# A change to a kernel

A Trainium2 kernel in raw Bass. Each change is traced through the code before it is run; then its result is given, and at the end why.

## The inputs

From the reference program:

~~~python
kernel_name = 'mk_gnn_resnorm_d2_gnn_r8_a479c0'
~~~

The reference program's inputs, by name, type and shape:

~~~text
x: float32 [1024, 768]
src: int32 [16384]
dst: int32 [16384]
L0_gnn_W1: float32 [768, 6144]
L0_gnn_a_src1: float32 [8, 768]
L0_gnn_a_dst1: float32 [8, 768]
L0_gnn_b1: float32 [6144]
L0_gnn_W2: float32 [6144, 768]
L0_gnn_a_src2: float32 [1, 768]
L0_gnn_a_dst2: float32 [1, 768]
L0_gnn_b2: float32 [768]
L1_gnn_W1: float32 [768, 768]
L1_gnn_b1: float32 [768]
L1_gnn_W2: float32 [768, 768]
L1_gnn_b2: float32 [768]
~~~

## The kernel

This version passes the check below. Parts that the changes do not touch are left out, as marked.

~~~python
import concourse.bass as bass
from concourse import mybir
from contextlib import ExitStack
F32 = mybir.dt.float32
F32R = mybir.dt.float32r
BF16 = mybir.dt.bfloat16
F16 = mybir.dt.float16
I16 = mybir.dt.int16
I32 = mybir.dt.int32
ALU = mybir.AluOpType
ACT = mybir.ActivationFunctionType
AX = mybir.AxisListType
P = 128
N = 1024
NB = N // P
D = 768
FB = D // P
HC = D // 2
H = 8
E = 16384
ET = E // P
HALF = N // 2
# ... lines 23 to 32 left out
def split_products(nc, out, stationary, moving, first, last, grouped=True):
# ... lines 34 to 37 left out
def gnn_resnorm(nc, x, src, dst, gat_w1, gat_a_src1, gat_a_dst1, gat_b1, gat_w2, gat_a_src2, gat_a_dst2, gat_b2,
                gcn_w1, gcn_b1, gcn_w2, gcn_b2, out):
    ctx = ExitStack()
    def sem(name):
        return nc.alloc_semaphore(name=name)
    with ctx:
# ... lines 44 to 53 left out
        ident = sb("ident", [P, P], F32)
# ... lines 55 to 65 left out
        psum = ctx.enter_context(nc.psum_tensor("psum", [P, 8 * 512], F32))
        banks = [psum[:, 512 * i:512 * (i + 1)] for i in range(8)]
# ... lines 68 to 75 left out
        def put(name, offset, shape, dt):
            size = 2 if dt in (BF16, F16, I16) else 4
            for n in shape[1:]:
                size *= n
            assert FREE + offset + size <= SBUF_TO, name
            return nc.alloc_sbuf_tensor_at(name, shape, dt, offset=FREE + offset)
# ... lines 82 to 89 left out
WD = 64
NW = N // WD
TG = 8
FIRM = 8
SLOTS = FIRM + 2
EP = ET // 2
U = 2 * H
def graph_and_layers(nc, sem, put, psum, banks, t):
    countT, ident, ones, ones_r = t["countT"], t["ident"], t["ones"], t["ones_r"]
# ... lines 99 to 104 left out
    xTh = put("xTh", 0, [P, FB, N], F32R)
    xTl = put("xTl", 24576, [P, FB, N], F32R)
# ... lines 107 to 114 left out
    a_bc = [put(f"a_bc{i}", 157696 + 4096 * i, [P, 2, CW], F32) for i in range(2)]
    staged = [put(f"staged{i}", 165888 + 2048 * i, [P, NB, P], BF16) for i in range(2)]
# ... lines 117 to 130 stand in the diff
    pair_i = put("pair_i", early + 11264, [NW, P], I32)
    win_i = put("win_i", early + 11776, [P, NW], I32)
# ... lines 133 to 140 stand in the diff
    win_f = put("win_f", late + 3200, [P, NW], F32)
    lane = put("lane", late + 3264, [P, NB * WD], F16)
    zero_b = put("zero_b", late + 4288, [P, 512], BF16)
    span = put("span", late + 5312, [P, 2], F32)
    range_f = put("range_f", late + 5344, [NW, 4], F32)
    range_i = put("range_i", late + 5376, [NW, 2], I32)
# ... lines 147 to 203 left out
    edges_in, rows_ready, const_g, const_v, const_c = (sem(n) for n in ("edges_in", "rows_ready", "const_g", "const_v", "const_c"))
    x_in = [sem(f"x_in{i}") for i in range(2)]
    key_int, key_made, keyT_full, low_out, key_out = (sem(n) for n in ("key_int", "key_made", "keyT_full", "low_out", "key_out"))
    span_done, touch_full, range_done = sem("span_done"), sem("touch_full"), sem("range_done")
# ... lines 208 to 214 stand in the diff
    staged_done, staged_turned, deg_sum, mask_done = sem("staged_done"), sem("staged_turned"), sem("deg_sum"), sem("mask_done")
    mask_out = [sem(f"mask_out{i}") for i in range(2)]
# ... lines 217 to 223 left out
    logit_sum, logitT_full, logitT_done, logits_out = (sem(n) for n in ("logit_sum", "logitT_full", "logitT_done", "logits_out"))
# ... lines 225 to 243 left out
    conv_sync, conv_gpsimd, conv_scalar, conv_vector, conv_tensor = graph_convolution(
        nc, put, banks, t, list(hot_ready + hot_free), agg_full, x1_normed, x1_out, sx_hi, sx_lo, bank_free, c_hi, c_loops)
# ... lines 246 to 257 left out
              [(NB - 2, 0), (NB - 1, 0), (NB - 2, 1), (NB - 1, 1)]
    def logits2_by(b, k):
# ... lines 260 to 272 stand in the diff
        if q % 3 == 1:
            return [(2 * (q // 3), 1, 0, CW // 2), (2 * (q // 3) + 1, 0, CW // 2, CW)]
# ... lines 275 to 281 left out
    def saved_steps(engine, g):
        q = ((g + 1) * P - 1) // CW
# ... lines 284 to 292 stand in the diff
            def load_weights(q):
                sp.dma_start(wr[q % 2][:, :, :], gat_w1[:, q * CW:(q + 1) * CW].rearrange("(f p) c -> p f c", p=P)).then_inc(w_in[q % 2], 16)
            def load_vectors(q):
                for k, name in enumerate(("gat_a_src1", "gat_a_dst1")):
# ... lines 297 to 300 left out
            def load_row(v):
                h = v % H
                sp.dma_start(row_bc[:, :], logits_d[h * NB:(h + 1) * NB, :].rearrange("b p -> (b p)").partition_broadcast(P)).then_inc(row_in, 16)
            def save_exponents(v):
                sp.wait_ge(expo_step, 4 * v + 4)
                if v >= 1:
                    sp.wait_ge(expo_in, 16 * v)
                sp.dma_start(expo_d.rearrange("k p -> p k"), expo[:, :, :].rearrange("p k c -> p (k c)"), allow_slow_non_contiguous=True).then_inc(expo_saved, 16)
            def spread_exponents(v):
                sp.wait_ge(expo_saved, 16 * (v + 1))
                if v >= 1:
                    sp.wait_ge(e_done, NB * v)
                sp.dma_start(expo_bc[:, :, :].rearrange("p k n -> p (k n)"), expo_d.rearrange("k p -> (k p)").partition_broadcast(P)).then_inc(expo_in, 16)
            def save_logits(m):
                sp.wait_ge(logitT_done, m + 1)
                sp.dma_start(logits_d[2 * NB * m:2 * NB * (m + 1), :], logitT[:, :]).then_inc(logits_out, 16)
# ... lines 317 to 321 left out
            def load_second(g):
                if g >= 3:
                    sp.wait_ge(w2_lo, g - 2)
                h, k = (g // FB) % H, g % FB
# ... lines 326 to 341 stand in the diff
                    n = q * NB + b
# ... lines 343 to 345 left out
                    if q < QN - 2 and b == 0:
# ... lines 347 to 350 left out
                        load_weights(q + 2)
# ... lines 352 to 358 left out
                    if n == STEPS - 1:
                        spread_exponents(1)
# ... lines 361 to 363 left out
                    if (q, b - 1) in MASK_AT:
# ... lines 365 to 388 stand in the diff
                load_second(g)
            for u in range(U):
                w = u + 2
                if u == U - 1:
# ... lines 393 to 398 left out
                    for i, name in enumerate(("gat_a_src2", "gat_a_dst2")):
                        sp.dma_start(a2_bc[:, i, :], t[name].rearrange("a c -> (a c)").partition_broadcast(P)).then_inc(a2_in, 16)
                for k in range(FB):
# ... lines 402 to 427 left out
                    if k == (0 if u % H else 2) and w < U:
                        save_exponents(w)
                        if w + 1 < U:
                            if u == 0:
                                save_logits(3)
                                sp.wait_ge(logits_out, 64)
# ... lines 434 to 457 left out
        def _(pool):
            nc.gpsimd.iota(lane_i[:, :], pattern=[[1, NB * WD]], base=0, channel_multiplier=0).then_inc(const_g, 1)
            nc.gpsimd.iota(pair_i[:, :], pattern=[[1, EP], [0, 2]], base=0, channel_multiplier=0).then_inc(const_g, 1)
            nc.gpsimd.iota(win_i[:, :], pattern=[[WD, NW]], base=0, channel_multiplier=0).then_inc(const_g, 1)
            nc.gpsimd.memset(ident[:, :], 0.0).then_inc(const_g, 1)
            pool.wait_ge(const_g, 4)
# ... lines 464 to 475 stand in the diff
                i = (q + 1) % 2
                for f in range(FB):
                    pool.wait_ge(w_hi, FB * (q + 1) + f + 1)
                    nc.gpsimd.tensor_tensor(wl[i][:, f, :], wr[i][:, f, :], wh[i][:, f, :].bitcast(F32), ALU.subtract).then_inc(w_lo, 1)
# ... lines 480 to 489 left out
        def _(act):
            def weights_high(q, f):
                act.wait_ge(w_in[q % 2], 16 * (q // 2 + 1))
                nc.scalar.copy(wh[q % 2][:, f, :], wr[q % 2][:, f, :]).then_inc(w_hi, 1)
# ... lines 494 to 524 stand in the diff
                    act.wait_ge(h_saved[n % 4], 16 * (n // 4))
                nc.scalar.copy(st[n % 4][:, :, 0, :], banks[n % 6][:, :].rearrange("p (g c) -> p g c", g=4)).then_inc(main_hi, 1)
# ... lines 527 to 534 left out
            def weight_high(v, i):
# ... lines 536 to 538 left out
                elif i == 0 and v >= 2:
                    act.wait_ge(a_full, (v - 1) * FB)
                nc.scalar.copy(ph[v % 2][:, i, :], pf[:, i % 2, :]).then_inc(p_hi, 1)
            for q in range(QN):
                for b in range(NB):
# ... lines 544 to 547 left out
                        exponentials(0, b)
# ... lines 549 to 557 stand in the diff
                        act.wait_ge(staged_turned, m + 1)
                        act.wait_ge(const_c, 3)
                        if m >= HNB + 2:
                            act.wait_ge(mask_out[m % 2], 16 * (m // 2))
# ... lines 562 to 571 stand in the diff
            def second_high(g):
# ... lines 573 to 575 left out
                elif g >= 3:
                    act.wait_ge(c_used, g - 2)
                nc.scalar.copy(w2h[:, g % 3, :], w2r[:, g % 3, :]).then_inc(w2_hi, 1)
# ... lines 579 to 590 left out
            def leave_direct(c):
                nc.scalar.copy(rows[c // 2][:, c % 2, 0:CW], direct(c)[:, :]).then_inc(rows_out, 1)
# ... lines 593 to 597 left out
            def leave_rest(i):
                act.wait_ge(rows_turned, 1)
                nc.scalar.copy(rows[i][:, :, CW:D], banks[1 + 3 * i][:, :].rearrange("p (c f) -> p c f", c=2)).then_inc(rows_out, 1)
# ... lines 601 to 722 left out
            for half in range(2):
                for i in range(NB + 1):
                    if i < NB:
                        if half == 1 and i == 0:
                            for k in range(2):
                                act.wait_ge(expo2_full, 3 + k)
                                nc.scalar.copy(expo_row[:, k, :], banks[7 - k][:, :]).then_inc(row_out, 1)
# ... lines 730 to 735 left out
                    if i >= 1:
# ... lines 737 to 739 left out
                        nc.scalar.copy(p2h[half][:, i - 1, :], pfb[:, (i - 1) % 2, :]).then_inc(p_hi, 1)
# ... lines 741 to 749 left out
        def _(dve):
            nc.vector.memset(zero_b[:, :], 0.0).then_inc(hot_free[0], SLOTS)
            nc.vector.memset(ones[:, :], 1.0).then_inc(const_c, 1)
            dve.wait_ge(const_c, 1)
            nc.vector.tensor_copy(ones_r[:, :], ones[:, :]).then_inc(hot_free[1], SLOTS)
            nc.vector.memset(unlinked[:, :], -NOT_LINKED).then_inc(const_c, 1)
            nc.vector.memset(minus_one[:, :], -1.0).then_inc(const_c, 1)
            dve.wait_ge(const_g, 3)
            nc.vector.tensor_copy(lane[:, :], lane_i[:, :]).then_inc(const_v, 1)
            nc.vector.tensor_copy(upto[:, :], pair_i[:, :]).then_inc(const_v, 1)
            nc.vector.tensor_copy(win_f[:, :], win_i[:, :]).then_inc(const_v, 1)
            dve.wait_ge(const_v, 3)
# ... lines 762 to 769 stand in the diff
            nc.vector.tensor_scalar(parts_i[:, 0, 1, :], edge_i[:, 0, :], 7, 6, ALU.logical_shift_right, ALU.logical_shift_left).then_inc(key_int, 1)
            nc.vector.tensor_scalar(parts_i[:, 1, 0, :], edge_i[:, 1, :], WD - 1, None, ALU.bitwise_and).then_inc(key_int, 1)
            dve.wait_ge(key_int, 1)
            nc.vector.tensor_copy(key_f[:, 1, :], parts_i[:, 1, 1, :]).then_inc(key_made, 1)
# ... lines 774 to 776 left out
            nc.vector.tensor_tensor(key_f[:, 0, :], parts_i[:, 0, 0, :], parts_i[:, 1, 0, :], ALU.add).then_inc(key_made, 1)
# ... lines 778 to 780 left out
            nc.vector.tensor_scalar(touch[:, 0, :], win_f[:, :], span[:, 0:1], float(-WD), ALU.subtract, ALU.is_gt).then_inc(span_done, 1)
            nc.vector.tensor_scalar(touch[:, 1, :], win_f[:, :], span[:, 1:2], None, ALU.is_le).then_inc(span_done, 1)
            dve.wait_ge(span_done, 4)
            nc.vector.tensor_tensor(touch[:, 0, :], touch[:, 0, :], touch[:, 1, :], ALU.mult).then_inc(span_done, 1)
            dve.wait_ge(keyT_full, 2)
            nc.vector.tensor_copy(keyT[:, 0:P], banks[6][:, 0:P]).then_inc(low_out, 1)
            dve.wait_ge(touch_full, 1)
            dve.wait_ge(const_v, 5)
            nc.vector.tensor_tensor(touchT[:, 0, :], banks[7][0:NW, 0:P], upto_end[0:NW, :], ALU.mult).then_inc(range_done, 1)
            nc.vector.tensor_tensor(touchT[:, 1, :], banks[7][0:NW, 0:P], upto[0:NW, :], ALU.mult).then_inc(range_done, 1)
# ... lines 791 to 794 left out
            nc.vector.tensor_scalar(range_f[:, 0:1], range_f[:, 0:1], FIRM / 2 + 1.0, -1.0, ALU.max, ALU.mult).then_inc(range_done, 1)
            dve.wait_ge(range_done, 5)
            nc.vector.tensor_scalar(range_f[:, 2:3], range_f[:, 0:1], float(EP), None, ALU.add).then_inc(range_done, 1)
            dve.wait_ge(range_done, 6)
            nc.vector.tensor_scalar(range_f[:, 3:4], range_f[:, 1:2], range_f[:, 2:3], FIRM / 2 + 1.0, ALU.subtract, ALU.max).then_inc(range_done, 1)
            dve.wait_ge(range_done, 7)
# ... lines 801 to 834 stand in the diff
                    dve.wait_ge(a_in[q % 2], 32 * (q // 2 + 1))
                dve.wait_ge(main_hi, n + 1)
                s = parts_before[n]
                for h, part, lo, hi in segments(q):
                    for k in range(2):
                        if s >= 2:
                            dve.wait_ge(part_sum, s - 1)
                        nc.vector.tensor_tensor_reduce(out=junk[:, s % 2, 0:hi - lo], in0=banks[n % 6][:, lo:hi], in1=a_bc[q % 2][:, k, lo:hi], scale=1.0,
                                                       scalar=0.0, op0=ALU.mult, op1=ALU.add,
                                                       accum_out=logit_parts[:, b, h, k, part:part + 1]).then_inc(part_sum, 1)
                        s += 1
            def logits_of(m):
                dve.wait_ge(part_sum, parts_before[3 * (m + 1) * NB])
                hs = slice(2 * m, 2 * m + 2)
# ... lines 849 to 852 left out
                nc.vector.tensor_scalar(src_logit02[:, hs, :], src_logit[:, hs, :], SLOPE, None, ALU.mult).then_inc(logit_sum, 1)
            def logits_turned(m, bank):
                dve.wait_ge(logitT_full, m + 1)
                if m >= 1:
                    dve.wait_ge(logits_out, 16 * m)
                nc.vector.tensor_copy(logitT[:, :], bank[0:2 * NB, 0:P]).then_inc(logitT_done, 1)
# ... lines 859 to 881 left out
            def weights(v, i):
# ... lines 883 to 890 left out
                nc.vector.scalar_tensor_tensor(out=pf[:, i % 2, :], in0=e1[:, i % 2, :], scalar=1.0,
                                               in1=countT[:, i, half * HALF:(half + 1) * HALF], op0=ALU.min, op1=ALU.mult).then_inc(p_full, 1)
            def weight_low(v, i):
                dve.wait_ge(p_hi, v * NB + i + 1)
                nc.vector.tensor_tensor(pl[v % 2][:, i, :], pf[:, i % 2, :], ph[v % 2][:, i, :].bitcast(F32), ALU.subtract).then_inc(p_lo, 1)
# ... lines 896 to 906 left out
            def sum_low(v):
                dve.wait_ge(sum_hi, v + 1)
                nc.vector.tensor_tensor(psum_l[:, :], psum_rows[:, :], psum_h[:, :].bitcast(F32), ALU.subtract).then_inc(sum_lo, 1)
            def second_low(g):
                dve.wait_ge(w2_hi, g + 1)
                nc.vector.tensor_tensor(w2l[:, g % 3, :], w2r[:, g % 3, :], w2h[:, g % 3, :].bitcast(F32), ALU.subtract).then_inc(w2_lo, 1)
            def inverse(v, bank):
# ... lines 914 to 916 left out
                nc.vector.reciprocal(rden[:, :], bank[:, :]).then_inc(rden_done, 1)
            for q in range(QN):
                for b in range(NB):
                    n = q * NB + b
                    logit_parts_of(q, b)
                    nc.vector.tensor_tensor(st[n % 4][:, :, 1, :], banks[n % 6][:, :].rearrange("p (g c) -> p g c", g=4),
# ... lines 923 to 944 stand in the diff
                        v = EXPONENTS_AT.index((q, b))
# ... lines 946 to 961 left out
            def average(g):
# ... lines 963 to 967 left out
                nc.vector.tensor_tensor(mean[:, g % 2, :], banks[6 + g % 2][:, :], rden[:, :], ALU.mult).then_inc(a_out, 1)
# ... lines 969 to 972 left out
            def head_low(g):
                dve.wait_ge(h_hi, g + 1)
                nc.vector.scalar_tensor_tensor(out=hl[:, g % 3, :], in0=he[:, g % 2, :], scalar=1.0, in1=hh[:, g % 3, :].bitcast(F32),
                                               op0=ALU.subtract, op1=ALU.subtract).then_inc(h_lo, 1)
# ... lines 977 to 1260 left out
            for c in range(HNB):
                loops_high(nc, ch, countT, ident, 0, c).then_inc(c_loops, 1)
# ... lines 1263 to 1272 left out
        def _(pe):
            pe.wait_ge(const_g, 5)
            for i in (1, 0):
                pe.wait_ge(key_made, 2 - i)
                nc.tensor.transpose(banks[6 - i][:, 0:P], key_f[:, i, :], ident[:, :]).then_inc(keyT_full, 1)
            pe.wait_ge(span_done, 5)
            nc.tensor.transpose(banks[7][0:NW, 0:P], touch[:, 0, :], ident[:, :]).then_inc(touch_full, 1)
            pe.wait_ge(rows_ready, 64)
            K = H * FB
            nc.tensor.transpose(banks[4][:, 0:K], rows_in[:, :], ident[0:K, 0:K])
            for i in range(3):
                last = nc.tensor.transpose(banks[4][:, 256 + i * FB:256 + (i + 1) * FB], small_in[:, i, :], ident[0:FB, 0:FB])
            last.then_inc(cols_full, 1)
            def turn_x(g):
# ... lines 1287 to 1343 stand in the diff
                    pe.wait_ge(w_lo, FB * q)
# ... lines 1345 to 1351 stand in the diff
                    if n == 0:
                        for part in (xTh, xTl):
                            for f in range(FB):
                                nc.tensor.matmul(banks[0][:, :], part[:, f, bs], wh[0][:, f, :], start=(part is xTh and f == 0), stop=False)
                        for f in range(FB):
                            pe.wait_ge(w0_lo, f + 1)
                            last = nc.tensor.matmul(banks[0][:, :], xTh[:, f, bs], wl[0][:, f, :], start=False, stop=(f == FB - 1))
                    for f in range(FB) if n else ():
# ... lines 1360 to 1389 stand in the diff
                g = u * FB + k
                pe.wait_ge(hc_in[g % 3], 16 * (g // 3 + 1))
                if g == 0:
                    pe.wait_ge(logitT_done, 3)
                elif g == 1:
                    pe.wait_ge(dinvT_done, 1)
                elif k == 0:
# ... lines 1397 to 1406 left out
            def project_turned(u, k):
# ... lines 1408 to 1410 left out
                first, final = u % H == 0 and k == 0, u % H == H - 1 and k == FB - 1
                if first and u:
                    pe.wait_ge(rows_out, 10)
                for j in range(2):
                    fs = slice(CW + j * P, CW + (j + 1) * P)
                    last = split_products(nc, banks[1 + 3 * j][:, :], (w2h[:, g % 3, fs], w2l[:, g % 3, fs]), (hh[:, g % 3, :], hl[:, g % 3, :]),
                                          first, final, grouped=False)
                if final:
                    last.then_inc(turn_full, 1)
            def project_direct(u, k, blocks):
                g = u * FB + k
                first, final = u % H == 0 and k == 0, u % H == H - 1 and k == FB - 1
                for c in blocks:
                    bs = slice(c * P, (c + 1) * P)
                    last = split_products(nc, direct(c)[:, :], (hh[:, g % 3, bs], hl[:, g % 3, bs]), (w2h[:, g % 3, 0:CW], w2l[:, g % 3, 0:CW]),
                                          first, final, grouped=False)
# ... lines 1427 to 1574 left out
def graph_convolution(nc, put, banks, t, spare, x1_agg, x1_normed, x1_out, sx_hi, sx_lo, bank_free, ch_hi, ch_loops):
    countT, ident, dinv, gcn_bias1 = t["countT"], t["ident"], t["dinv"], t["gcn_bias1"]
# ... lines 1577 to 1648 left out
    def gpsimd(pool):
# ... lines 1650 to 1652 left out
        for i in range(NB):
            count = rows[:, i % HNB, 0:HALF]
# ... lines 1655 to 1679 left out
        for half in range(2):
# ... lines 1681 to 1725 left out
        for half in range(2):
# ... lines 1727 to 1806 left out
    def tensor(pe, many):
        pe.wait_ge(ch_hi, NB)
        pe.wait_ge(ch_loops, HNB)
        for group in ((0, 1, 2, 3), (4, 5)):
# ... lines 1811 to 1826 left out
            for f in group:
                nc.tensor.matmul(banks[f][:, :], xl[:, NB - 1, f * P:(f + 1) * P], ch[:, NB - 1, :], start=False, stop=True,
                                 skip_group_check=True).then_inc(y_full, 1)
        for half in range(2):
# ... lines 1831 to 1833 left out
            for f in range(FB) if half else ():
                bank = banks[f % 2]
# ... lines 1836 to 1931 left out
~~~

## The check

Each version is built for the chip and then run in the instruction-level simulator with its race detector on. The run must end, and the outputs must be finite and agree with the reference within bounds. A version can fail by a data race, a semaphore race, a deadlock, NaN or inf, wrong values, a read of memory that it has not written, or a refusal by the build. The simulator fills memory that was never written with NaN and refuses most reads of bytes that still belong to an earlier tile. The race detector takes semaphore waits and drains, with what follows from them, as order. Queue order serves between TensorE's matmuls and transposes, except in the row-tile case below; on another engine it does not order a compute instruction's write after an earlier compute instruction's read, whatever the distance. It also counts as data races, when nothing orders them, two engines on one PSUM bank and 32-partition quadrant, reads included; two matmuls from different row tiles of one tiling mode into one bank and quadrant; and two Pool instructions in which different Q7 cores both read or both write the same 16 partitions, the cores being counted from each operand's start partition. A wait on an engine's compute instruction covers its earlier compute instructions. Most reads of SBUF or PSUM bytes last written under another tensor's name are refused, padding included.

## Change 1, to the kernel above

~~~diff
--- before.py
+++ after.py
@@ -117,14 +117,14 @@
     lane_sums = put("lane_sums", 169984, [P, N], F32)
     ident_b = put("ident_b", 179200, [P, P], BF16)
     mask_late = put("mask_late", 174080, [P, 2, N], BF16)
-    hot_low = put("hot_low", 86016, [P, 2 * ET * P], BF16)
-    xr = put("xr", 118784, [P, NB, D], F32)
-    hot_key = [put("hot_key0", 143360, [P, SLOTS, NB * WD], BF16), put("hot_key1", 165888, [P, SLOTS, NB * WD], BF16)]
+    hot_key = [put("hot_key0", 86016, [P, SLOTS, NB * WD], BF16), put("hot_key1", 165888, [P, SLOTS, NB * WD], BF16)]
+    hot_low = [put("hot_low0", 96256, [P, P, SLOTS], BF16), put("hot_low1", 176128, [P, P, SLOTS], BF16)]
+    xr = put("xr", 102400, [P, NB, D], F32)
     early = 24576
     edge_i = put("edge_i", early, [P, 2, P], I32)
     parts_i = put("parts_i", early + 1024, [P, 2, 2, P], I32)
     lanes = put("lanes", 180224, [P, P, TG], I16)
-    key16 = put("key16", 182272, [P, P], I16)
+    key16 = put("key16", 182272, [P, 2 * P], I16)
     rows_in = put("rows_in", early + 7168, [H * FB, P], F32)
     small_in = put("small_in", early + 7680, [FB, 3, P], F32)
     lane_i = put("lane_i", early + 9216, [P, NB * WD], I32)
@@ -133,8 +133,7 @@
     touchT = put("touchT", early + 12288, [NW, 2, P], F32)
     late = 184320
     key_f = put("key_f", late, [P, 2, P], F32)
-    neg_ident = put("neg_ident", 177152, [P, P], F32R)
-    keyT = put("keyT", late + 5408, [P, 2 * P], F32)
+    keyT = put("keyT", 182784, [P, 2 * P], F32)
     upto = put("upto", late + 2048, [NW, P], F32)
     upto_end = put("upto_end", late + 2560, [NW, P], F32)
     touch = put("touch", late + 3072, [P, 2, NW], F32)
@@ -208,7 +207,6 @@
     low_hot, lanes_made = sem("low_hot"), sem("lanes_made")
     hot_ready = [sem(f"hot_ready{w}") for w in range(NW)]
     hot_free = [sem(f"hot_free{w}") for w in range(NW)]
-    x_less = sem("x_less")
     count_full, count_out = sem("count_full"), sem("count_out")
     cols_full, cols_done = sem("cols_full"), sem("cols_done")
     x_turned, x_hi, x_lo = sem("x_turned"), sem("x_hi"), sem("x_lo")
@@ -260,13 +258,19 @@
         return LOGITS2.index((b, k)) + 1
     STEPS = QN * NB
     XG = 2 * FB
-    XA = 4
-    BLOCK_AT = {(b // 2, 1 + 4 * (b % 2)): b for b in range(NB)}
-    MASK_AT = {(b // 2, 3 + 4 * (b % 2)): b for b in range(NB)}
-    LOGITS_AT = {3 * m + 4: m for m in range(3)}
-    SUMS_AT = [(1, 2), (1, 6), (2, 2), (2, 6)]
+    X_AFTER = {0: range(FB, FB + 4), 1: range(FB + 4, XG)}
+    HOT_A = {2 * w + 1: w for w in range(NW)}
+    HOT_B = {2 * w + 2: w for w in range(NW)}
+    COUNT_AFTER = {2 * w + 4: w for w in range(NW)}
+    QM = 5
+    BLOCK_AT = {(QM + b // 2, 1 + 4 * (b % 2)): b for b in range(NB)}
+    MASK_AT = {(QM + b // 2, 3 + 4 * (b % 2)): b for b in range(NB)}
+    TURN_AT = {(4, 4): 0, (9, 2): 1, (10, 4): 2}
+    TURNED_AT = {(4, 5): 0, (9, 3): 1, (10, 6): 2}
+    SAVE_AT = {(4, 7): 0, (9, 5): 1, (11, 0): 2}
+    SUMS_AT = [(5, 2), (5, 6), (6, 2), (6, 6)]
     DEG_PARTS = len(SUMS_AT)
-    EXPONENTS_AT = [(5, 4), (6, 4), (9, 4)]
+    EXPONENTS_AT = [(7, 1), (8, 1), (10, 5)]
     def segments(q):
         if q % 3 == 0:
             return [(2 * (q // 3), 0, 0, CW)]
@@ -284,9 +288,9 @@
         for i in range(4):
             engine.wait_ge(h_saved[i], 16 * (2 * q + 2))
     def x_bank(g):
-        return banks[g % 4]
-    def count_bank(j):
-        return banks[4 + j % 4]
+        return banks[g if g < FB else (6, 7, 4, 5, 6, 7)[g - FB]]
+    def count_bank(w):
+        return banks[6 + w % 2]
     with nc.Block() as block:
         @block.sync
         def _(sp):
@@ -326,16 +330,12 @@
                 sp.dma_start(w2r[:, g % 3, :], gat_w2[h * D + k * P:h * D + (k + 1) * P, :]).then_inc(w2_in[g % 3], 16)
             sp.dma_start(edge_i[:, 0, :], t["src"].rearrange("(t p) -> t p", p=P)).then_inc(edges_in, 16)
             sp.dma_start(edge_i[:, 1, :], t["dst"].rearrange("(t p) -> t p", p=P)).then_inc(edges_in, 16)
-            sp.dma_start(rows_in[:, :], t["gat_b1"].rearrange("(k p) -> k p", p=P)).then_inc(rows_ready, 16)
-            for i, name in enumerate(("gat_a_src2", "gat_a_dst2")):
-                sp.dma_start(small_in[:, i, :], t[name].rearrange("a (k p) -> (a k) p", p=P)).then_inc(rows_ready, 16)
-            sp.dma_start(small_in[:, 2, :], t["gcn_b1"].rearrange("(k p) -> k p", p=P)).then_inc(rows_ready, 16)
             for i in range(2):
                 sp.dma_start(xr[:, i * HNB:(i + 1) * HNB, :], x[i * HALF:(i + 1) * HALF, :].rearrange("(b p) f -> p b f", p=P)).then_inc(x_in[i], 16)
-            load_weights(0)
+                if i == 0:
+                    load_weights(0)
             load_vectors(0)
             load_vectors(1)
-            sp.wait_ge(x_turned, XG)
             load_weights(1)
             for q in range(QN):
                 for b in range(NB):
@@ -365,24 +365,25 @@
                         save_mask(MASK_AT[(q, b - 1)])
                     if b == 0 and (q - 1, NB - 1) in MASK_AT:
                         save_mask(MASK_AT[(q - 1, NB - 1)])
-                    if q in LOGITS_AT and b == 5:
-                        save_logits(LOGITS_AT[q])
-                    if (q, b) == (5, 0):
+                    if (q, b) in SAVE_AT:
+                        save_logits(SAVE_AT[(q, b)])
+                    if (q, b) == (5, 1):
+                        sp.wait_ge(count_out, NW)
                         sp.wait_ge(logits_out, 16)
                         load_row(0)
-                    if (q, b) == (5, 3):
+                    if (q, b) == (7, 4):
+                        save_exponents(0)
+                        load_row(1)
+                    if (q, b) == (7, 7):
+                        spread_exponents(0)
+                    if (q, b) == (8, 4):
+                        save_exponents(1)
+                    if (q, b) == (10, 0):
+                        sp.wait_ge(logits_out, 32)
+                        load_row(2)
+                    if (q, b) == (10, 4):
                         sp.wait_ge(dinvT_done, 1)
                         sp.dma_start(dinv_d, dinvT[:, :]).then_inc(dinv_out, 16)
-                    if (q, b) == (5, 6):
-                        save_exponents(0)
-                        load_row(1)
-                    if (q, b) == (6, 3):
-                        spread_exponents(0)
-                    if (q, b) == (6, 6):
-                        save_exponents(1)
-                    if (q, b) == (8, 0):
-                        sp.wait_ge(logits_out, 32)
-                        load_row(2)
             for i in range(4):
                 sp.wait_ge(h_saved[i], 16 * STEPS // 4)
             for g in range(3):
@@ -464,12 +465,13 @@
             nc.gpsimd.affine_select(out=ident[:, :], in_=ident[:, :], compare_op=ALU.not_equal, fill=1.0, base=0,
                                     pattern=[[-1, P]], channel_multiplier=1).then_inc(const_g, 1)
             nc.gpsimd.iota(lanes[:, :, :], pattern=[[1, P], [0, TG]], base=0, channel_multiplier=0).then_inc(lanes_made, 1)
-            pool.wait_ge(count_out, NW)
-            for done in hot_ready + hot_free:
-                pool.sem_clear(done)
             for q in range(QN - 1):
-                for b in (2 * q, 2 * q + 1):
-                    if b < NB:
+                if q == QM:
+                    pool.wait_ge(count_out, NW)
+                    for done in hot_ready + hot_free:
+                        pool.sem_clear(done)
+                for b in (2 * (q - QM), 2 * (q - QM) + 1):
+                    if 0 <= b < NB:
                         if b >= 2:
                             pool.wait_ge(staged_turned, b - 1)
                         nc.gpsimd.tensor_copy(staged[b % 2][:, :, :], countT[:, :, b * P:(b + 1) * P]).then_inc(staged_done, 1)
@@ -494,31 +496,26 @@
             def x_high(g):
                 act.wait_ge(x_turned, g + 1)
                 nc.scalar.copy(xTh[:, g % FB, (g // FB) * HALF:(g // FB + 1) * HALF], x_bank(g)[:, :]).then_inc(x_hi, 1)
-            def x_low(g):
-                act.wait_ge(x_less, g + 1)
-                nc.scalar.copy(xTl[:, g % FB, (g // FB) * HALF:(g // FB + 1) * HALF], x_bank(g)[:, :]).then_inc(x_lo, 1)
+            nc.scalar.dma_start(rows_in[:, :], t["gat_b1"].rearrange("(k p) -> k p", p=P)).then_inc(rows_ready, 16)
+            for i, name in enumerate(("gat_a_src2", "gat_a_dst2")):
+                nc.scalar.dma_start(small_in[:, i, :], t[name].rearrange("a (k p) -> (a k) p", p=P)).then_inc(rows_ready, 16)
+            nc.scalar.dma_start(small_in[:, 2, :], t["gcn_b1"].rearrange("(k p) -> k p", p=P)).then_inc(rows_ready, 16)
             act.wait_ge(keyT_full, 1)
-            nc.scalar.copy(key16[:, :], banks[5][:, 0:P]).then_inc(key_out, 1)
+            nc.scalar.copy(key16[:, 0:P], banks[5][:, 0:P]).then_inc(key_out, 1)
             act.wait_ge(cols_full, 1)
             nc.scalar.copy(ident_b[:, :], ident[:, :]).then_inc(cols_done, 1)
             nc.scalar.copy(bias1[:, :], banks[4][:, 0:H * FB]).then_inc(cols_done, 1)
             nc.scalar.copy(a2_cols[:, :, :], banks[4][:, 256:256 + 2 * FB].rearrange("p (k c) -> p c k", k=2)).then_inc(cols_done, 1)
             nc.scalar.copy(gcn_bias1[:, :], banks[4][:, 256 + 2 * FB:256 + 3 * FB]).then_inc(cols_done, 1)
-            for half in range(2):
-                for g in range(half * XA, half * XA + XA):
-                    x_high(g)
-                act.wait_ge(range_done, 9)
-                for g in range(half * XA, half * XA + XA):
-                    x_low(g)
-            for w in range(NW):
+            for g in range(FB):
+                if g == 0:
+                    act.wait_ge(key_made, 2)
+                x_high(g)
+            for f in range(FB):
+                weights_high(0, f)
+            def count_leaves(w):
                 act.wait_ge(count_full, w + 1)
                 nc.scalar.copy(countT[:, :, w * WD:(w + 1) * WD], count_bank(w)[:, :].rearrange("p (s d) -> p s d", s=NB)).then_inc(count_out, 1)
-                if w < XA:
-                    x_high(2 * XA + w)
-                if 1 <= w <= XA:
-                    x_low(2 * XA + w - 1)
-                if w in range(2, 2 + FB):
-                    weights_high(0, w - 2)
             def main_high(n):
                 act.wait_ge(main_full, n + 1)
                 if n >= 4:
@@ -549,9 +546,16 @@
                     main_high(q * NB + b)
                     if q == QN - 1 and b >= 1:
                         weight_high(0, b - 1)
+                    if q == 0 and b in X_AFTER:
+                        for g in X_AFTER[b]:
+                            x_high(g)
+                    if q * NB + b in COUNT_AFTER:
+                        count_leaves(COUNT_AFTER[q * NB + b])
                     if q + 1 < QN and 1 <= b <= FB:
                         if b == 1 and q >= 1:
                             act.wait_ge(main_full, q * NB)
+                        elif b == 1:
+                            act.wait_ge(x_turned, XG)
                         weights_high(q + 1, b - 1)
                     if (q, b) in MASK_AT:
                         m = MASK_AT[(q, b)]
@@ -562,10 +566,10 @@
                         for i in range(2):
                             nc.scalar.activation(mask_of(m)[:, i * 512:(i + 1) * 512], banks[6 + i][:, :], ACT.Relu, bias=unlinked[:, 0:1],
                                                  scale=NOT_LINKED).then_inc(mask_done, 1)
-                    if (q, b) == (4, 6):
+                    if (q, b) == (9, 6):
                         act.wait_ge(deg_step, 3)
                         nc.scalar.activation(deg[:, :], deg[:, :], ACT.Sqrt).then_inc(root_done, 1)
-                    if (q, b) == (5, 2):
+                    if (q, b) == (10, 2):
                         act.wait_ge(dinvT_full, 1)
                         nc.scalar.copy(dinvT[:, :], banks[7][0:NB, 0:P]).then_inc(dinvT_done, 1)
             weight_high(0, NB - 1)
@@ -762,8 +766,6 @@
             nc.vector.tensor_scalar(upto_end[:, :], upto[:, :], -1.0, float(EP), ALU.mult, ALU.add).then_inc(const_v, 1)
             dve.wait_ge(const_v, 4)
             nc.vector.tensor_scalar(upto[:, :], upto[:, :], 1.0, None, ALU.add).then_inc(const_v, 1)
-            dve.wait_ge(const_g, 5)
-            nc.vector.tensor_scalar(neg_ident[:, :], ident[:, :], -1.0, None, ALU.mult).then_inc(const_c, 1)
             dve.wait_ge(edges_in, 32)
             nc.vector.tensor_scalar(parts_i[:, 1, 1, :], edge_i[:, 0, :], P - 1, None, ALU.bitwise_and).then_inc(key_int, 1)
             nc.vector.tensor_scalar(parts_i[:, 0, 0, :], edge_i[:, 1, :], 6, 9, ALU.logical_shift_right, ALU.logical_shift_left).then_inc(key_int, 1)
@@ -801,34 +803,39 @@
             nc.vector.tensor_scalar(range_f[:, 2:3], range_f[:, 2:3], 2.0, None, ALU.mult).then_inc(range_done, 1)
             dve.wait_ge(range_done, 8)
             nc.vector.tensor_copy(range_i[:, :], range_f[:, 2:4]).then_inc(range_done, 1)
-            dve.wait_ge(key_out, 1)
-            dve.wait_ge(lanes_made, 1)
-            for j in range(ET // TG):
-                nc.vector.tensor_tensor(hot_low[:, 0:P * ET].rearrange("p (l t) -> p l t", t=ET)[:, :, j * TG:(j + 1) * TG], lanes[:, :, :],
-                                        key16[:, j * TG:(j + 1) * TG].unsqueeze(1).to_broadcast([P, P, TG]), ALU.is_equal).then_inc(low_hot, 1)
-            dve.wait_ge(range_done, 9)
-            dve.wait_ge(low_out, 1)
-            first = dve.value_load(range_i[0:1, 0:1], min_val=0, max_val=ET - SLOTS)
-            pairs = dve.value_load(range_i[0:1, 1:2], min_val=FIRM // 2 + 1, max_val=EP)
-            for w in range(NW):
+            def x_low(g):
+                dve.wait_ge(x_hi, g + 1)
+                ns = slice((g // FB) * HALF, (g // FB + 1) * HALF)
+                nc.vector.tensor_tensor(xTl[:, g % FB, ns], x_bank(g)[:, :], xTh[:, g % FB, ns].bitcast(F32), ALU.subtract).then_inc(x_lo, 1)
+            def hot_some(w, first, js):
+                for j in js:
+                    nc.vector.tensor_scalar(hot_key[w % 2][:, j, :], lane[:, :], keyT[:, bass.ds(first + j, 1)], float(-NB * WD * w),
+                                            ALU.subtract, ALU.is_equal).then_inc(hot_ready[w], 1)
+            def hot_begin(w, first):
                 if w >= 2:
                     dve.wait_ge(count_full, w - 1)
-                for j in range(FIRM):
-                    nc.vector.tensor_scalar(hot_key[w % 2][:, j, :], lane[:, :], keyT[:, bass.ds(first + j, 1)], float(-NB * WD * w),
-                                            ALU.subtract, ALU.is_equal).then_inc(hot_ready[w], 1)
-                    if j == 4 and w + 1 < NW:
-                        next_first = dve.value_load(range_i[w + 1:w + 2, 0:1], min_val=0, max_val=ET - SLOTS)
-                if w + 1 < NW:
-                    next_pairs = dve.value_load(range_i[w + 1:w + 2, 1:2], min_val=FIRM // 2 + 1, max_val=EP)
+                nc.vector.tensor_tensor(hot_low[w % 2][:, :, 0:FIRM], lanes[:, :, :],
+                                        key16[:, bass.ds(first, FIRM)].unsqueeze(1).to_broadcast([P, P, FIRM]), ALU.is_equal).then_inc(hot_ready[w], 1)
+                hot_some(w, first, range(FIRM // 2))
+            def hot_end(w, first):
+                hot_some(w, first, range(FIRM // 2, FIRM))
+                pairs = dve.value_load(range_i[w:w + 1, 1:2], min_val=FIRM // 2 + 1, max_val=EP)
                 with dve.Fori(FIRM // 2, pairs) as q:
+                    dve.wait_ge(hot_free[w], q * 2 + 2)
+                    nc.vector.tensor_tensor(hot_low[w % 2][:, :, FIRM:SLOTS], lanes[:, :, 0:2],
+                                            key16[:, bass.ds(q * 2 + first, 2)].unsqueeze(1).to_broadcast([P, P, 2]), ALU.is_equal).then_inc(hot_ready[w], 1)
                     for j in range(2):
-                        dve.wait_ge(hot_free[w], q * 2 + (j + 1))
                         nc.vector.tensor_scalar(hot_key[w % 2][:, FIRM + j, :], lane[:, :], keyT[:, bass.ds(q * 2 + first + j, 1)], float(-NB * WD * w),
                                                 ALU.subtract, ALU.is_equal).then_inc(hot_ready[w], 1)
-                first, pairs = next_first, next_pairs
+            for g in range(FB):
+                x_low(g)
             for f in range(FB):
                 dve.wait_ge(w_hi, f + 1)
                 nc.vector.tensor_tensor(wl[0][:, f, :], wr[0][:, f, :], wh[0][:, f, :].bitcast(F32), ALU.subtract).then_inc(w0_lo, 1)
+            dve.wait_ge(range_done, 9)
+            dve.wait_ge(low_out, 1)
+            dve.wait_ge(key_out, 1)
+            dve.wait_ge(lanes_made, 1)
             def logit_parts_of(q, b):
                 n = q * NB + b
                 if b == 0:
@@ -923,22 +930,32 @@
                                             st[n % 4][:, :, 0, :].bitcast(F32), ALU.subtract).then_inc(main_lo, 1)
                     if q % 3 == 2 and b == NB - 1 and q < QN - 1:
                         logits_of(q // 3)
-                    if q in LOGITS_AT and b == 3:
-                        logits_turned(LOGITS_AT[q], banks[6])
+                    if q == 0 and b in X_AFTER:
+                        for g in X_AFTER[b]:
+                            x_low(g)
+                    if n in HOT_B:
+                        hot_end(HOT_B[n], first)
+                    if n in HOT_A:
+                        w = HOT_A[n]
+                        first = dve.value_load(range_i[w:w + 1, 0:1], min_val=0, max_val=ET - SLOTS)
+                        hot_begin(w, first)
+                    if (q, b) in TURNED_AT:
+                        logits_turned(TURNED_AT[(q, b)], banks[6])
                     if (q, b) in SUMS_AT:
+                        dve.wait_ge(count_out, NW)
                         ts = slice(SUMS_AT.index((q, b)) * N // DEG_PARTS, (SUMS_AT.index((q, b)) + 1) * N // DEG_PARTS)
                         nc.vector.tensor_reduce(lane_sums[:, ts], countT[:, :, ts].rearrange("p s n -> p n s"), AX.X, ALU.add).then_inc(deg_sum, 1)
-                    if (q, b) == (4, 5):
+                    if (q, b) == (9, 5):
                         dve.wait_ge(deg_sum, DEG_PARTS + 1)
                         nc.vector.tensor_scalar(deg[:, :], banks[7][:, 0:NB], 1.0, None, ALU.add).then_inc(deg_step, 1)
                         dve.wait_ge(deg_step, 1)
                         nc.vector.tensor_scalar(many[:, 0:NB], deg[:, :], EXACT_COUNT, None, ALU.is_gt).then_inc(deg_step, 1)
                         dve.wait_ge(deg_step, 2)
                         nc.vector.tensor_reduce(many[:, NB:NB + 1], many[:, 0:NB], AX.X, ALU.add).then_inc(deg_step, 1)
-                    if (q, b) == (4, 7):
+                    if (q, b) == (9, 7):
                         dve.wait_ge(root_done, 1)
                         nc.vector.reciprocal(dinv[:, :], deg[:, :]).then_inc(dinv_done, 1)
-                    if (q, b) == (5, 2):
+                    if (q, b) == (10, 2):
                         dve.wait_ge(many_full, 1)
                         nc.vector.tensor_copy(many_i[0:1, 0:1], banks[6][0:1, 0:1]).then_inc(many_done, 1)
                     if (q, b) in EXPONENTS_AT:
@@ -1287,57 +1304,38 @@
                 f, half = g % FB, g // FB
                 if f == 0:
                     pe.wait_ge(x_in[half], 16)
-                if g >= 4:
+                if g == 4:
+                    pe.wait_ge(cols_done, 4)
+                if g == 5:
+                    pe.wait_ge(key_out, 1)
+                if g == FB:
+                    pe.wait_ge(low_out, 1)
+                    pe.wait_ge(range_done, 2)
+                if g >= FB + 4:
                     pe.wait_ge(x_lo, g - 3)
                 for j in range(4):
                     last = nc.tensor.matmul(x_bank(g)[:, j * P:(j + 1) * P], xr[:, 4 * half + j, f * P:(f + 1) * P], ident[:, :],
-                                            start=(j == 0), stop=False, is_transpose=True, skip_group_check=True)
+                                            start=(j == 0), stop=(j == 3), is_transpose=True, skip_group_check=True)
                 last.then_inc(x_turned, 1)
-            def lessen_x(g):
-                f, half = g % FB, g // FB
-                pe.wait_ge(x_hi, g + 1)
-                nc.tensor.matmul(x_bank(g)[:, :], neg_ident[:, :], xTh[:, f, half * HALF:(half + 1) * HALF],
-                                 start=False, stop=True, skip_group_check=True).then_inc(x_less, 1)
-            pe.wait_ge(low_out, 1)
-            pe.wait_ge(key_out, 1)
-            pe.wait_ge(const_c, 4)
-            for half in range(2):
-                for g in range(half * XA, half * XA + XA):
-                    turn_x(g)
-                if half == 0:
-                    pe.wait_ge(range_done, 9)
-                    first = pe.value_load(range_i[0:1, 0:1], min_val=0, max_val=ET - SLOTS)
-                    pairs = pe.value_load(range_i[0:1, 1:2], min_val=FIRM // 2 + 1, max_val=EP)
-                for g in range(half * XA, half * XA + XA):
-                    lessen_x(g)
-            pe.wait_ge(cols_done, 4)
-            pe.wait_ge(low_hot, ET // TG)
-            for w in range(NW):
+            def count(w, pairs):
                 bank = count_bank(w)
-                if w >= 4:
-                    pe.wait_ge(count_out, w - 3)
+                if w >= 2:
+                    pe.wait_ge(count_out, w - 1)
                 for j in range(FIRM):
-                    pe.wait_ge(hot_ready[w], j + 1)
-                    mm = nc.tensor.matmul(bank[:, :], hot_low[:, bass.ds(first + j, P, ET)], hot_key[w % 2][:, j, :],
+                    pe.wait_ge(hot_ready[w], j + 2)
+                    mm = nc.tensor.matmul(bank[:, :], hot_low[w % 2][:, :, j], hot_key[w % 2][:, j, :],
                                           start=(j == 0), stop=False, skip_group_check=True)
                     if j == 0 and 2 <= w + 1 < NW:
                         mm.then_inc(hot_free[w + 1], SLOTS)
-                    if j == 4 and w + 1 < NW:
-                        next_first = pe.value_load(range_i[w + 1:w + 2, 0:1], min_val=0, max_val=ET - SLOTS)
-                if w + 1 < NW:
-                    next_pairs = pe.value_load(range_i[w + 1:w + 2, 1:2], min_val=FIRM // 2 + 1, max_val=EP)
                 with pe.Fori(FIRM // 2, pairs) as q:
                     for j in range(2):
-                        pe.wait_ge(hot_ready[w], q * 2 + (j + 1))
-                        nc.tensor.matmul(bank[:, :], hot_low[:, bass.ds(q * 2 + first + j, P, ET)], hot_key[w % 2][:, FIRM + j, :],
+                        pe.wait_ge(hot_ready[w], q * 3 + (j - 1))
+                        nc.tensor.matmul(bank[:, :], hot_low[w % 2][:, :, FIRM + j], hot_key[w % 2][:, FIRM + j, :],
                                          start=False, stop=False, skip_group_check=True).then_inc(hot_free[w], 1)
-                first, pairs = next_first, next_pairs
                 nc.tensor.matmul(bank[:, 0:P], zero_b[:, 0:P], zero_b[:, 0:P], start=False, stop=True, skip_group_check=True).then_inc(count_full, 1)
-                if w < XA:
-                    turn_x(2 * XA + w)
-                if 1 <= w <= XA:
-                    lessen_x(2 * XA + w - 1)
-            pe.wait_ge(x_lo, XG)
+            for g in range(FB):
+                turn_x(g)
+            pe.wait_ge(x_lo, FB)
             pe.wait_ge(w_hi, FB)
             for q in range(QN):
                 if q >= 1:
@@ -1345,7 +1343,7 @@
                 for b in range(NB):
                     n = q * NB + b
                     if n == 4:
-                        pe.wait_ge(count_out, NW)
+                        pe.wait_ge(x_lo, XG)
                     if n >= 6:
                         pe.wait_ge(main_lo, n - 5)
                     bs = slice(b * P, (b + 1) * P)
@@ -1360,30 +1358,42 @@
                         last = split_products(nc, banks[n % 6][:, :], (xTh[:, f, bs], xTl[:, f, bs]), (wh[q % 2][:, f, :], wl[q % 2][:, f, :]),
                                               f == 0, f == FB - 1)
                     last.then_inc(main_full, 1)
+                    if n in X_AFTER:
+                        for g in X_AFTER[n]:
+                            turn_x(g)
+                    if n + 1 in COUNT_AFTER:
+                        w = COUNT_AFTER[n + 1]
+                        pairs = pe.value_load(range_i[w:w + 1, 1:2], min_val=FIRM // 2 + 1, max_val=EP)
+                    if n in COUNT_AFTER:
+                        count(COUNT_AFTER[n], pairs)
                     if (q, b) in BLOCK_AT:
                         m = BLOCK_AT[(q, b)]
                         pe.wait_ge(staged_done, m + 1)
-                        if m >= 1:
+                        if m == 0:
+                            pe.wait_ge(logitT_done, 1)
+                        else:
                             pe.wait_ge(mask_done, 2 * m)
                         for s in range(NB):
                             last = nc.tensor.matmul(banks[6 + s // 4][:, (s % 4) * P:(s % 4 + 1) * P], staged[m % 2][:, s, :], ident_b[:, :],
                                                     start=True, stop=True)
                         last.then_inc(staged_turned, 1)
-                    if (q, b) == (4, 0):
+                    if (q, b) == (9, 0):
                         pe.wait_ge(mask_done, 2 * NB)
                         pe.wait_ge(deg_sum, DEG_PARTS)
                         for i in range(NB):
                             last = nc.tensor.matmul(banks[7][:, i:i + 1], lane_sums[:, i * P:(i + 1) * P], ones[:, 0:1], start=True, stop=True)
                         last.then_inc(deg_sum, 1)
-                    if q in LOGITS_AT and b == 1:
-                        m = LOGITS_AT[q]
+                    if (q, b) in TURN_AT:
+                        m = TURN_AT[(q, b)]
                         pe.wait_ge(logit_sum, 3 * m + 3)
-                        if m == 1:
+                        if m == 0:
+                            pe.wait_ge(count_out, NW)
+                        elif m == 2:
                             pe.wait_ge(many_done, 1)
                         nc.tensor.transpose(banks[6][0:2 * NB, 0:P], src_logit[:, 2 * m:2 * m + 2, :].rearrange("p h b -> p (h b)"), ident[:, :]).then_inc(logitT_full, 1)
-                    if (q, b) == (5, 1):
+                    if (q, b) == (10, 1):
                         pe.wait_ge(dinv_done, 1)
-                        pe.wait_ge(logitT_done, 1)
+                        pe.wait_ge(logitT_done, 2)
                         nc.tensor.transpose(banks[7][0:NB, 0:P], dinv[:, :], ident[:, :]).then_inc(dinvT_full, 1)
                         nc.tensor.matmul(banks[6][0:1, 0:1], many[:, NB:NB + 1], ones[:, 0:1], start=True, stop=True).then_inc(many_full, 1)
             def gather(u, k):
~~~

### Trace

1. Hunks in order.
 - Layout: hot_key0 to 86016, hot_low becomes two [P,P,SLOTS] buffers (96256, 176128), xr to 102400, key16 doubled, keyT to 182784, neg_ident gone.
 - Semaphore x_less gone.
 - Schedule tables: counts spread over n=4..34, blocks and masks from q=5, logits, sums and exponents later; x_bank and count_bank changed.
 - SP: small loads move to ACT; `sp.wait_ge(x_turned, XG)` removed; saves and loads rescheduled.
 - Pool: the count_out wait and sem_clear move to q==5.
 - ACT: x_high, count_leaves and weights_high reordered.
 - DVE: x_low by subtraction; hot_begin and hot_end.
 - PE: lessen_x removed; count() interleaved with main steps.

2. Bytes. hot_key0 is 10·512·2=10240, so 86016..96256; hot_low0 is 128·10·2=2560, to 98816; xr is 24576, so 102400..126976. hot_key1 runs 165888..176128, hot_low1 to 178688, ident_b 179200..179456, lanes 180224..182272, key16 to 182784, keyT to 183808, late at 184320. No printed buffers live together overlap here. staged, lane_sums and mask_late lie under hot_key1/hot_low1; step 9 treats them.

3. Does `load_weights(1)` without its x_turned wait hit xr? The wr/wh/wl placements are left out. In the passing code wr[1] was loaded while hot_low at 86016..118784 was still read, so it avoids that range, and the wait guarded the old xr. The new ACT line `elif b == 1: act.wait_ge(x_turned, XG)` guards wh[1], and Pool's wl[1] follows w_hi. Printed lines show no collision; wr[1]'s bytes stay unseen.

4. Does xTl (24576..49152) overwrite early data too soon? x_low(0) covers edge_i/parts_i. Its x_hi wait follows ACT's key_made 2, which covers the DVE reads up to the one that made key_f[:, 0, :]; DVE's own span_done 4 wait covers its reads for span. PE's column transposes precede x_turned 3, and lane_i's read was waited by const_v 3. x_low(3), 36864.., covers touchT, whose DVE readers come before the range_done waits. Ordered.

5. PSUM for x. g=0..5 use banks 0..5. Bank 4 waits cols_done 4, bank 5 waits key_out 1. g=6..11 use 6,7,4,5,6,7. Bank 6 waits low_out, bank 7 range_done 2, and banks 4,5 are free because PE passed x_lo 6. g=10 waits x_lo 7, g=11 waits 8. Main n=0..3 writes banks 0..3 and reads only columns 0..511; n=4 waits x_lo 12 before bank 4. x_low waits x_hi, so ACT and DVE never meet in one bank. Transposes with start only at j=0 clear the bank, and later columns overwrite where the bit is clear, as the Trainium skill's PSUM page describes. The subtraction has a single PSUM input. Values are x−xTh as required.

6. Does PE read range_i before it is written? PE's range_done 9 wait is gone; only range_done 2 remains. The first value_load comes after n=3. PE has by then waited `x_lo, FB`, and x_low is issued on DVE after the range_i copy; a wait on a DVE instruction covers its earlier ones. DVE itself waits range_done 9, low_out, key_out and lanes_made before the main loop. Closed.

7. Count arithmetic. hot_begin gives hot_ready 1 for the low tensor, then 5; hot_end makes it 9. PE waits j+2, so 2 at j=0 and 9 at j=7. In Fori q=4 DVE waits hot_free≥10 and yields 10, 11, 12; PE waits q·3−1=11, then 12. q=5: DVE waits 12, reaches 15; PE waits 14, 15. A last trip q=63 has 188 and 189 against 9+60·3=189. Hot_free starts at 10 for w=0,1 and gets 10 from the first matmul of count(w−1) for w≥2. Before overwriting slots, hot_begin waits count_full w−1, which is the end of count(w−2). Slot pairs 8,9 wait both earlier matmuls.
 Indexing: hot_low[:, :, j] selects label l for tile first+j, stride 10 bf16, 128 columns. key16's ds stays within the written 128 columns, since keyT took the same columns for the same first and pairs. Static maximum 118+126+2=246 fits 256.

8. Deadlock? With more than 5 pairs, DVE is inside hot_end(w) at n=2w+2 until PE's count(w) at n=2w+4. PE's main 2w+4 needs main_lo 2w−1, and DVE has already made 2w+3. For w=2, PE at n=8 also needs w_lo 6. Pool gets those from ACT's weights_high(1,5) at step 6, after count_leaves(1), and count(1) finishes because DVE's hot_end(1) ran at n=4. ACT's main_high(8) needs h_saved of step 4, whose main_lo is done. Generally weights for q+1 need count 4q+1, fed by DVE at 8q+4. count(w) waits count_out w−1, ACT's step 2w, with no dependence on the stalled DVE step. For w=15: begin n=31, end n=32, count n=34, which is (4,2). No cycle.

9. Reuse after counts. Pool waits count_out 16 at q=5 before the clears and staged writes. PE's last hot_free increments precede count_full 16, and its hot_ready waits are satisfied by then. DVE waits count_out 16 before lane_sums. mask_late follows staged_turned, hence Pool's wait. Range m: Pool gives b=0..7 at q=5..8, matching BLOCK_AT; block 1 at (5,5) waits mask_done 2 from ACT's (5,3).

10. Banks 6 and 7 afterwards. Turn 0 at (4,4) waits count_out 16; block 0 waits logitT_done 1. (9,0) waits mask_done 16. Turn 1 at (9,2) has logit_sum 6 from q=5; bank 6 is free after the masks. (10,1) waits logitT_done 2 and dinv_done; turn 2 at (10,4) waits many_done, with logit_sum 9 from q=8. Logit saves at (4,7), (9,5), (11,0) precede their readers: row 0 waits logits_out 16, row 2 waits 32. Exponents at (7,1), (8,1), (10,5) follow load_row at (5,1), (7,4), (10,0). No stall.

11. Remaining places. lane, zero_b, range_i and keyT must now live until q=4 beside junk, logit_parts and st, whose placements are left out. No printed line puts one over another. The small loads on ACT keep four increments of 16 against rows_ready 64. The removed const_c increment has no remaining printed wait above 3.

12. The riskiest new access is PE's value_load of range_i, closed by the x_lo wait; next is the slot-pair reuse, closed by hot_free q·2+2. Printed lines show no fault. Unseen placements sharing bytes with the longer-lived hot buffers leave some risk of a data race. The forecast is a pass.

Verdict before the run: it passes the check (chance of passing: 75 in 100).

### Result

The version passed the check. It also gave the right result on a Trainium2 chip.

## Why change 1 passed

A near version failed with a data race:

~~~text
PsumBankConflict: PSUM bank conflict (core 0): PE WRITE(psum) and the earlier DVE READ(psum) both use PSUM bank 6, partitions 0-31, and nothing orders them: the earlier instruction is DVE instruction #495 and engine PE is only synchronized with DVE instructions through #476.
Prior Instruction I-6470 : DVE TensorCopy wait:S[logitT_full]>=1 out=[dt.float32@logitT_116_set:[[128, 16], [1, 128]]] in=[dt.float32@psum_set+3072:[[4096, 16], [1, 128]]]  update:S[logitT_done]++1
[cut]
~~~

From that version to this one:

~~~diff
--- before.py
+++ after.py
@@ -555,4 +555,6 @@
                         if b == 1 and q >= 1:
                             act.wait_ge(main_full, q * NB)
+                        elif b == 1:
+                            act.wait_ge(x_turned, XG)
                         weights_high(q + 1, b - 1)
                     if (q, b) in MASK_AT:
@@ -1368,5 +1370,7 @@
                         m = BLOCK_AT[(q, b)]
                         pe.wait_ge(staged_done, m + 1)
-                        if m >= 1:
+                        if m == 0:
+                            pe.wait_ge(logitT_done, 1)
+                        else:
                             pe.wait_ge(mask_done, 2 * m)
                         for s in range(NB):
~~~

The easiest break is bank 6 when logits and masks meet. PE turns the first logits there at `(4, 4)`. DVE copies them out at `(4, 5)` with `logits_turned(..., banks[6])`. Block 0 then writes `banks[6 + s // 4]` at `(5, 1)`, which is n = 41.

There the `main_lo` wait asks for 36, so it covers DVE only through step 35, `(4, 3)`. `staged_done` comes from Pool, which waits for ACT's `count_out`. Neither covers the DVE copy. The line that does is `if m == 0: pe.wait_ge(logitT_done, 1)`.

The near version had only `if m >= 1`, so block 0 had no such wait. Its message names the DVE TensorCopy with `S[logitT_full]>=1` that increments `logitT_done`, against a PE write to bank 6; that the write is block 0's matmul is likely. In the kernel before the change, blocks and masks ran in q = 0 to 3 and the first logit turn came at q = 4, so no mask block followed it.

The deciding rule, that two engines on one bank and quadrant need an order, is in the message and the Trainium skill's PSUM page. The other added wait, `act.wait_ge(x_turned, XG)`, has no failing run of its own here.

The trace in hindsight. The forecast was right. Step 10 decided the case with "block 0 waits logitT_done 1", the very wait the near version lacks, although step 12 ranked the `range_i` load and the slot-pair reuse as riskier. The recount agrees: hot_ready reaches 9 before the loop and 9 + 60·3 = 189 at q = 63, and the last count falls at n = 34. Steps 3 and 11 rested on left-out placements of `wr`, `st`, `junk` and `logit_parts`; the pass settles that no overlap there trips the checker. The chip run gave the right result as well.

To carry over. When work sharing a PSUM bank is moved to a new place in a schedule, list the bank's new previous reader and check that the first writer, often the m = 0 case without the usual wait, is ordered after that reader: by a wait on its semaphore or on a later compute instruction of its engine, or by other waits or drains that cover it.
